# A change to a kernel

A Trainium2 kernel in Tile. Each change is traced through the code before it is run; then its result is given, and at the end why.

## The inputs

The reference program's inputs, by name, type and shape:

~~~text
x: float32 [16, 256, 256]
ctx_1024: float32 [16, 120, 256]
g_xattn: float32 [1]
g_ffn: float32 [1]
L0_xattn_pe: float32 [512, 64]
L0_xattn_W_in: float32 [256, 256]
L0_xattn_b_in: float32 [256]
L0_xattn_g_ln: float32 [256]
L0_xattn_beta_ln: float32 [256]
L0_xattn_Wp1: float32 [64, 320]
L0_xattn_bp1: float32 [320]
L0_xattn_Wp2: float32 [320, 256]
L0_xattn_bp2: float32 [256]
L0_xattn_a: float32 [1]
L0_xattn_g1: float32 [256]
L0_xattn_be1: float32 [256]
L0_xattn_W1a: float32 [256, 512]
L0_xattn_b1a: float32 [512]
L0_xattn_W1b: float32 [512, 256]
L0_xattn_b1b: float32 [256]
L0_xattn_g2: float32 [256]
L0_xattn_be2: float32 [256]
L0_xattn_W2a: float32 [256, 512]
L0_xattn_b2a: float32 [512]
L0_xattn_W2b: float32 [512, 256]
L0_xattn_b2b: float32 [256]
L0_ffn_Wm: float32 [256, 256]
L0_ffn_bm: float32 [256]
L0_ffn_expert_emb: float32 [32, 16]
L0_ffn_W1: float32 [16, 32, 128]
L0_ffn_b1: float32 [16, 128]
L0_ffn_W2: float32 [16, 128, 32]
L0_ffn_b2: float32 [16, 32]
L0_ffn_Wo: float32 [256, 256]
L0_ffn_bo: float32 [256]
~~~

## The kernel

This version passes the check below.

~~~python
from contextlib import ExitStack
from functools import partial
from itertools import chain
import concourse.bass as bass
import concourse.tile as tile
from concourse import mybir
from concourse.masks import make_identity
from concourse._compat import with_exitstack
FP = mybir.dt.float32
FR = mybir.dt.float32r
I32 = mybir.dt.int32
AF = mybir.ActivationFunctionType
ALU = mybir.AluOpType
AX = mybir.AxisListType
PSUM = bass.MemoryType.PSUM
DRAM = bass.MemoryType.DRAM
P = 128
B, L, D = 16, 256, 256
S = 120
SH = S // 2
LF = 512
DPOS = 64
DP1 = DPOS + D
DFF = 2 * D
NM = DFF // P
H, HD, E, I = 8, 32, 16, 128
NT = B * L // P
NB = 8
TB = 512
EPS = 1e-5
PW = 320
CH = 8
NK = D // CH
KST = 3 * HD + 2
GE = 2
AHEAD = 3
LOG2E = 1.4426950408889634
MAGIC = 1.5 * 2**23 + 127
EXP2 = (-0.00132646, 0.00967162, -0.05550735, 0.2402224, -0.69314698)
NH = 4
N1 = 4
BY_SCALAR = 8, 0, 0
FINISH = 8 * 3 * D
ROUTE = 8 * P + 12 * TB + 7 * TB + 4 * P
MLP = 8 * P + 24 * TB + 12 * NM * D
IDLE = 2 * TB
PARTS = 1, 1, 1
HALVES = ("turn", "first", "turn", "first"), ("conv", "second", "conv", "second")
SHARES = ("gpsimd", 0, 3), ("vector", 3, 2), ("vector", 5, 3)
AT = 5, 7, 9
SPARSE = 2
LAG = 2
LOAD = E + 2
LASTS = 20, 20
SWITCH = 20, 16
COLS, at = {}, 0
for name, n in (
    ("bp1", 3), ("bp2", 2), ("g1", 2), ("be1", 2), ("b1a", 4), ("g2", 2), ("be2", 2), ("b2a", 4),
    ("bm", 2), ("b2", 16), ("a", 1), ("g_xattn", 1), ("g_ffn", 1),
):
    COLS[name] = at
    at += n
NCOL = at
ROWS_Z = {n: i * D for i, n in enumerate(("b_in", "g_ln", "beta_ln"))}
ROWS = {n: i * D for i, n in enumerate(("b1b", "b2b", "bo"))}
NROW = 3 * D
@with_exitstack
def block_kernel(
    ctx: ExitStack, tc, x, ctx_t, pe_t, cols, rows_z, rows, W_in, Wp1, Wp2, W1a, W1b, W2a, W2b,
    Wm, emb, W1, b1, W2, Wo, out,
):
    nc = tc.nc
    dram = ctx.enter_context(tc.tile_pool(name="dram", bufs=1, space=DRAM))
    base = ctx.enter_context(tc.tile_pool(name="base", bufs=1))
    const = ctx.enter_context(tc.tile_pool(name="const", bufs=1))
    small = ctx.enter_context(tc.tile_pool(name="small", bufs=2))
    x_tiles = x.rearrange("(t p) d -> p t d", p=P)
    out_tiles = out.rearrange("(t p) d -> p t d", p=P)
    cv = const.tile([P, NCOL], FP, name="cv")
    ident = const.tile([P, P], FP, name="ident")
    rev = const.tile([P, E], FP, name="rev")
    Y = const.tile([P, NT, D], FP, name="Y")
    mv1 = const.tile([P, NT, 2], FP, name="mv1")
    mv2 = const.tile([P, NT, 2], FP, name="mv2")
    mv3 = const.tile([P, NT, 2], FP, name="mv3")
    def col(name, i=0, n=P):
        c = COLS[name] + i
        return cv[0:n, c : c + 1]
    def scalar(name, func):
        t = const.tile([P, 1], FP, name=f"s_{name}")
        nc.scalar.activation(t, col(name), func)
        return t
    def split(hi, lo, src, scale, eng=None):
        eng = eng or nc.vector
        eng.tensor_scalar(hi, src, scale, None, ALU.mult)
        nc.vector.scalar_tensor_tensor(lo, src, scale, hi.bitcast(FP), ALU.mult, ALU.subtract)
    def rsqrt_eps(name, v, n, parts=P, twice=False, pool=small):
        m = 2 * n if twice else n
        ve, r, t = (
            pool.tile([P, m], FP, name=f"{name}_{k}", tag=f"{name}_{k}", bufs=2)[0:parts]
            for k in ("ve", "r", "t")
        )
        nc.vector.tensor_scalar(ve[:, 0:n], v, EPS, None, ALU.add)
        if twice:
            nc.vector.tensor_scalar(ve[:, n:], v, 1 + EPS, EPS * EPS, ALU.mult, ALU.add)
        nc.vector.tensor_scalar(
            t.bitcast(I32), ve.bitcast(I32), 1, None, ALU.arith_shift_right
        )
        nc.vector.tensor_scalar(
            r.bitcast(I32), t.bitcast(I32), -1.0, float(0x5F3759DF), ALU.mult, ALU.add
        )
        for _ in range(3):
            nc.vector.scalar_tensor_tensor(t, r, -0.5, r, ALU.mult, ALU.mult)
            nc.vector.tensor_tensor(t, t, ve, ALU.mult)
            nc.vector.scalar_tensor_tensor(r, t, 1.5, r, ALU.add, ALU.mult)
        return r
    def stats(mv, i, src, parts=P):
        st = small.tile([P, 6], FP, name="bn", tag="bn", bufs=4)[0:parts]
        nc.vector.bn_stats(st, src)
        nc.vector.bn_aggr(mv[0:parts, i, :], st)
    def normed(dst, src, mv, t0, r, by_scalar):
        mean = mv[:, t0 : t0 + 4, 0]
        if by_scalar:
            off = small.tile([P, 4], FP, name="off", tag="off", bufs=4)
            nc.vector.scalar_tensor_tensor(off, mean, -1.0, r, ALU.mult, ALU.mult)
        for j in range(4):
            c = slice(j, j + 1)
            if by_scalar:
                nc.scalar.activation(
                    dst[:, j, :], src[:, j, :], AF.Identity, bias=off[:, c], scale=r[:, c]
                )
            else:
                nc.vector.tensor_scalar(
                    dst[:, j, :], src[:, j, :], mean[:, c], r[:, c], ALU.subtract, ALU.mult
                )
    def parted(dst, src, row, n):
        for j in range(0, 4, 4 // n):
            k = slice(j, j + 4 // n)
            nc.gpsimd.tensor_tensor(
                dst[:, k, :], src[:, k, :], row.unsqueeze(1).to_broadcast([P, 4 // n, D]), ALU.add
            )
    def three(out, pairs):
        n = len(pairs)
        for i, ((l_hi, l_lo), (r_hi, r_lo)) in enumerate(pairs):
            for j, (l, r) in enumerate(((l_hi, r_hi), (l_hi, r_lo), (l_lo, r_hi))):
                nc.tensor.matmul(
                    out=out, lhsT=l, rhs=r, start=(i == 0 and j == 0),
                    stop=(i == n - 1 and j == 2),
                )
    def shift_through(ps, w, be, b, dst):
        for m in range(NM):
            for k in range(2):
                nc.tensor.matmul(
                    out=ps[:, m : m + 1], lhsT=w[:, k, bass.ts(m, P)], rhs=col(be, k),
                    start=(k == 0), stop=(k == 1),
                )
            yield
        c = COLS[b]
        nc.vector.tensor_tensor(dst, ps[:, 0:NM], cv[:, c : c + NM], ALU.add)
    def pair(pool, name, shape, bufs=1):
        return tuple(
            pool.tile(shape, FR, name=f"{name}_{k}", tag=f"{name}_{k}", bufs=bufs)
            for k in ("hi", "lo")
        )
    places = [None]
    def turn(job, bank):
        places.append(places.pop(0))
        job.nt = places[0] or pair(base, "nt", [P, 2, TB])
        for k in range(2):
            ps = bank("turn")
            for j in range(4):
                nc.tensor.transpose(ps[:, bass.ts(j, P)], job.n[:, j, bass.ts(k, P)], ident)
            hi, lo = (t[:, k] for t in job.nt)
            nc.scalar.copy(hi, ps)
            nc.vector.tensor_tensor(lo, ps, hi.bitcast(FP), ALU.subtract)
            yield 4 * P
    def project(ps, job, w, m):
        hi, lo = job.nt
        c = bass.ts(m, P)
        three(ps, [((w[0][:, k, c], w[1][:, k, c]), (hi[:, k], lo[:, k])) for k in range(2)])
    behind = {}
    def first(job, bank, w, b, bh, by_table):
        job.s = []
        for m in range(NM):
            ps = bank("first")
            project(ps, job, w, m)
            hi, lo = pair(s_in[0], "s", [P, TB], s_in[1])
            job.s.append((hi, lo))
            f = base.tile([P, TB], FP, name="silu", tag="silu", bufs=2)
            if by_table:
                nc.scalar.activation(hi, ps, AF.Silu, bias=b[:, m : m + 1])
                behind["act"] = nc.scalar.activation(f, ps, AF.Silu, bias=b[:, m : m + 1])
            else:
                nc.scalar.activation(f, ps, AF.Tanh, bias=bh[:, m : m + 1], scale=0.5)
                nc.vector.tensor_scalar(f, f, 0.5, 0.5, ALU.mult, ALU.add)
                nc.vector.scalar_tensor_tensor(f, ps, b[:, m : m + 1], f, ALU.add, ALU.mult)
                nc.vector.tensor_copy(hi, f)
            eng = nc.vector if by_table and m >= NM // 2 else nc.gpsimd
            ins = eng.tensor_tensor(lo, f, hi.bitcast(FP), ALU.subtract)
            if eng is nc.gpsimd:
                behind["pool"] = ins
            yield 6 * TB
    def second(job, bank, v, done, wide):
        s = job.s
        def part(ps, j2, j, k, halves, whole):
            c = bass.ts(2 * j2 + j, P)
            for i, (l, r) in halves:
                nc.tensor.matmul(
                    out=ps[:, j, :], lhsT=s[k][l][:, c], rhs=v[r][:, k],
                    start=(k == 0 and i == 0 and not (whole and j)),
                    stop=(k == NM - 1 and i == 2 and not (whole and not j)),
                )
        halves = tuple(enumerate(((0, 0), (0, 1), (1, 0))))
        def two():
            return bank("second").rearrange("p (j d) -> p j d", j=2)
        if wide:
            both = [two(), two()]
            for k in range(NM):
                for h in (halves[:2], halves[2:]):
                    for j in range(4):
                        part(both[j // 2], j // 2, j % 2, k, h, True)
                if k < NM - 1:
                    yield
            for j2 in range(2):
                done(j2, both[j2])
            yield
            return
        for j2 in range(2):
            ps = two()
            for j in range(2):
                for k in range(NM):
                    part(ps, j2, j, k, halves, False)
                if j == 0:
                    yield 3 * NM * D
            done(j2, ps)
            yield 3 * NM * D
    class Mlp2:
        def __init__(self, i):
            self.i = i
        def norms(self):
            t0 = 4 * self.i
            for j in range(4):
                stats(mv2, t0 + j, Y[:, t0 + j, :])
            self.r = rsqrt_eps("r2", mv2[:, t0 : t0 + 4, 1], 4)
        def prep(self):
            t0 = 4 * self.i
            self.x = base.tile([P, 4, D], FP, name="xr", tag="xr")
            nc.sync.dma_start(self.x, x_tiles[:, t0 : t0 + 4, :])
            self.n = base.tile([P, 4, D], FP, name="n", tag="n")
            normed(self.n, Y[:, t0 : t0 + 4, :], mv2, t0, self.r, self.i < BY_SCALAR[1])
            nc.vector.scalar_tensor_tensor(
                self.x, Y[:, t0 : t0 + 4, :], tgx, self.x, ALU.mult, ALU.add
            )
            parted(self.x, self.x, tb2b, PARTS[0])
        def first(self, bank):
            return first(self, bank, w2, b2f, b2h, self.i < 2)
        def second(self, bank):
            t0 = 4 * self.i
            def done(j2, ps):
                y = Y[:, t0 + 2 * j2 : t0 + 2 * j2 + 2, :]
                nc.vector.scalar_tensor_tensor(
                    y, ps, tgx, self.x[:, 2 * j2 : 2 * j2 + 2, :], ALU.mult, ALU.add
                )
                for j in (t0 + 2 * j2, t0 + 2 * j2 + 1):
                    stats(mv3, j, Y[:, j, :])
            return second(self, bank, v2, done, self.i < 2)
    def exp(d, y, m, p):
        nc.vector.tensor_scalar(y, d, LOG2E, -126.0, ALU.mult, ALU.max)
        nc.vector.tensor_scalar(m, y, MAGIC, None, ALU.add)
        nc.vector.scalar_tensor_tensor(y, m, MAGIC, y, ALU.subtract, ALU.subtract)
        nc.vector.tensor_scalar(m.bitcast(I32), m.bitcast(I32), 23, None, ALU.logical_shift_left)
        nc.vector.tensor_scalar(p, y, EXP2[0], EXP2[1], ALU.mult, ALU.add)
        nc.vector.tensor_tensor(p, p, y, ALU.mult)
        for c in EXP2[2:]:
            nc.vector.scalar_tensor_tensor(p, p, c, y, ALU.add, ALU.mult)
        nc.vector.scalar_tensor_tensor(y, p, 1.0, m, ALU.add, ALU.mult)
    NG = 4 * H
    grp = [P, NG, E]
    g_d = {}
    class Route:
        def __init__(self, i):
            self.i = i
        def norms(self):
            t0 = 4 * self.i
            self.r = rsqrt_eps("r3", mv3[:, t0 : t0 + 4, 1], 4)
        def prep(self):
            t0 = 4 * self.i
            y = Y[:, t0 : t0 + 4, :]
            self.n = base.tile([P, 4, D], FP, name="n", tag="n")
            normed(self.n, y, mv3, t0, self.r, self.i < BY_SCALAR[2])
            parted(y, y, tbo, PARTS[2])
        def first(self, bank):
            self.t = pair(route, "t", [P, 2, TB])
            self.td = dram.tile([2, 2, HD, 4, TB], FP, name="t_d", tag="t_d", bufs=2)
            for q in range(2):
                hi, lo = (t[:, q] for t in self.t)
                ps = bank("first")
                project(ps, self, wm, q)
                nc.scalar.activation(hi, ps, AF.Identity, bias=col("bm", q))
                nc.vector.scalar_tensor_tensor(
                    lo, ps, col("bm", q), hi.bitcast(FP), ALU.add, ALU.subtract
                )
                for k, t in enumerate((hi, lo)):
                    nc.sync.dma_start(
                        self.td[q, k].rearrange("r h t -> h r t"), t.bitcast(FP)
                    )
                yield 6 * TB
        def second(self, bank):
            ps = bank("second")
            pairs = [((bd[0][:, q], bd[1][:, q]), tuple(t[:, q] for t in self.t)) for q in range(2)]
            three(ps, pairs)
            lgt = route.tile([P, TB], FP, name="gt", tag="gt")
            nc.scalar.copy(lgt, ps)
            lg = bank("turn")
            for j in range(4):
                nc.tensor.transpose(lg[:, bass.ts(j, P)], lgt[:, bass.ts(j, P)], ident)
            lg = lg.rearrange("p (j q n) -> p j q n", j=4, q=2)
            lg = lg.rearrange("p j q (g e) -> p (j q g) e", e=E)
            def t3(name):
                return route.tile(grp, FP, name=name, tag=name)
            def t2(name):
                return small.tile([P, NG], FP, name=name, tag=name)
            def wide(t):
                return t.unsqueeze(2).to_broadcast(grp)
            top = t2("top")
            nc.vector.tensor_reduce(top, lg, AX.X, ALU.max)
            d = t3("d")
            nc.vector.tensor_tensor(d, lg, wide(top), ALU.subtract)
            yield 7 * TB
            c, one = t3("c"), t3("one")
            ex = t3("ex")
            if self.i:
                exp(d, ex, c, one)
                yield
            else:
                nc.scalar.activation(ex, d, AF.Exp)
            revb = rev.unsqueeze(1).to_broadcast(grp)
            nc.vector.scalar_tensor_tensor(c, d, 0.0, revb, ALU.is_equal, ALU.mult)
            k1 = t2("k1")
            nc.vector.tensor_reduce(k1, c, AX.X, ALU.max)
            nc.vector.tensor_tensor(one, c, wide(k1), ALU.is_equal)
            yield
            nc.vector.scalar_tensor_tensor(d, one, -3e38, d, ALU.mult, ALU.add)
            nc.vector.tensor_reduce(top, d, AX.X, ALU.max)
            nc.vector.tensor_tensor(c, d, wide(top), ALU.is_equal)
            yield
            nc.vector.tensor_tensor(c, c, revb, ALU.mult)
            nc.vector.tensor_reduce(k1, c, AX.X, ALU.max)
            yield
            total = t2("total")
            nc.vector.tensor_reduce(total, ex, AX.X, ALU.add)
            rden = t2("rden")
            nc.vector.reciprocal(rden, total)
            nc.vector.tensor_tensor(d, c, wide(k1), ALU.is_equal)
            nc.gpsimd.tensor_tensor(one, one, d, ALU.add)
            nc.gpsimd.tensor_tensor(ex, ex, one, ALU.mult)
            nc.gpsimd.tensor_tensor(ex, ex, wide(rden), ALU.mult)
            self.ex = ex
            yield
            yield
        def last(self, bank):
            ex = self.ex
            ps = bank("turn")
            for j in range(4):
                nc.tensor.transpose(
                    ps[:, bass.ts(j, P)],
                    ex[:, 8 * j : 8 * j + 8, :].rearrange("p h e -> p (h e)"), ident,
                )
            gt = route.tile([P, TB], FP, name="gt", tag="gt")
            nc.vector.tensor_copy(gt, ps)
            gd = dram.tile([P, TB], FP, name="g_d", tag="g_d", bufs=2)
            nc.sync.dma_start(gd, gt)
            g_d[self.i] = gd
            yield 4 * P
    def some(gen, n=1):
        for _ in range(n):
            next(gen, None)
    def load_stacks(i, td):
        for q in range(2):
            t = stacks[(2 * i + q) % 3]
            for part, n in ((0, 2), (2 * HD, 1)):
                src = bass.AP(
                    tensor=td.tensor, offset=td.offset + 2 * q * HD * 4 * TB,
                    ap=[[4 * TB, n * HD], [1, 4 * TB]],
                )
                nc.sync.dma_start(
                    t[part : part + n * HD].rearrange("p h t -> p (h t)").bitcast(FP), src
                )
    with ExitStack() as ph:
        banks = {
            name: ph.enter_context(tc.tile_pool(name=f"b_{name}", bufs=2, space=PSUM))
            for name in ("turn", "first", "second", "conv")
        }
        def bank(name):
            return banks[name].tile([P, TB], FP, name=f"b_{name}", tag=f"b_{name}")
        early = ph.enter_context(tc.tile_pool(name="early", bufs=2, side="right"))
        s_in = early, NM + 2
        cst = ph.enter_context(ExitStack())
        conv_p = cst.enter_context(tc.tile_pool(name="conv_p", bufs=1, side="right"))
        front_st = ph.enter_context(ExitStack())
        front = front_st.enter_context(tc.tile_pool(name="front", bufs=1))
        zn = conv_p.tile([S, (D + 1) * B], FP, name="zn")
        w1 = tuple(early.tile([P, 2, DFF], FR, name=f"w1_{k}", bufs=1) for k in ("hi", "lo"))
        v1 = tuple(early.tile([P, NM, D], FR, name=f"v1_{k}", bufs=1) for k in ("hi", "lo"))
        filt_d = dram.tile([D, 2 * PW], FP, name="filt_d")
        xs, hankel = {}, {}
        bc = early.tile([P, NROW], FP, name="bc", bufs=1)
        def row(name):
            return bc[:, ROWS[name] : ROWS[name] + D]
        def load_x(i):
            xs[i] = early.tile([P, 4, D], FP, name="xb", tag="xb", bufs=3)
            queue = nc.gpsimd if 2 <= i <= N1 else nc.sync
            queue.dma_start(xs[i], x_tiles[:, 4 * i : 4 * i + 4, :])
        def hank_tile():
            return conv_p.tile([P, CH * L], FP, name="hk", tag="hk", bufs=NH)
        def load_hankel(n):
            t = hank_tile()[0:S].rearrange("p (c l) -> p c l", c=CH)
            for par in range(2):
                src = bass.AP(
                    tensor=filt_d.tensor,
                    offset=filt_d.offset + n * CH * 2 * PW + par * PW,
                    ap=[[1, SH], [2 * PW, CH], [1, L]],
                )
                nc.sync.dma_start(t[par * SH : (par + 1) * SH], src)
            hankel[n] = t
        def staged(src, k, n, queue):
            t = early.tile([P, 4 * D], FP, name="stage", tag="stage", bufs=2)
            t = t.rearrange("p (k n) -> p k n", n=n)[:, 0:k]
            queue.dma_start(t, src)
            return t
        f1, f2, *f3 = (hank_tile() for _ in range(NH))
        s1 = f1[:, 0 : 3 * LF].rearrange("p (m l) -> p m l", m=3)
        window = f1[:, 3 * LF :]
        pe_sb = f2[0:DPOS, 0:LF]
        wp1 = f2[0:DPOS, LF : LF + DP1]
        wp2 = f2[:, LF + DP1 : LF + DP1 + 3 * D].rearrange("p (m d) -> p m d", m=3)
        nc.sync.dma_start(cv, cols)
        nc.sync.dma_start(pe_sb, pe_t)
        nc.sync.dma_start(wp1, Wp1)
        nc.sync.dma_start(wp2[:, 0:2, :], Wp2[0 : 2 * P, :].rearrange("(c p) n -> p c n", p=P))
        nc.sync.dma_start(wp2[0:DPOS, 2, :], Wp2[2 * P : DP1, :])
        w_in = front.tile([P, 2, D], FP, name="w_in")
        nc.scalar.dma_start(w_in, W_in.rearrange("(c p) n -> p c n", p=P))
        ctx_r = ctx_t.rearrange("(c p) n -> p c n", p=P)
        ctx_sb = [
            t[:, 8 * S * g : 8 * S * (g + 1)].rearrange("p (c n) -> p c n", c=2)
            for t, g in ((f3[0], 0), (f3[0], 1), (f3[1], 0), (f3[1], 1))
        ]
        def load_ctx(g):
            nc.scalar.dma_start(ctx_sb[g], ctx_r[:, :, bass.ts(g, 4 * S)])
        load_ctx(0)
        bz = front.tile([P, 3 * D], FP, name="bz")
        nc.scalar.dma_start(bz, rows_z.partition_broadcast(P))
        load_x(0)
        for g in (1, 2, 3):
            load_ctx(g)
        w1a = staged(W1a.rearrange("(c p) n -> p c n", p=P), 2, DFF, nc.sync)
        nc.scalar.dma_start(bc, rows.partition_broadcast(P))
        w1b = staged(W1b.rearrange("(c p) n -> p c n", p=P), NM, D, nc.sync)
        load_x(1)
        for t, step, start in ((window, 1, 0), (rev, -1, E)):
            nc.gpsimd.iota(
                t, pattern=[[step, t.shape[1]]], base=start, channel_multiplier=0,
                allow_small_or_imprecise_dtypes=True,
            )
        make_identity(nc, ident)
        ones = front.tile([P, 8 * TB // P], FR, name="ones")
        nc.gpsimd.memset(ones.bitcast(FP), 1.0)
        nc.scalar.copy(ones, ones.bitcast(FP))
        unit = dram.tile([P, 8 * TB // P], FP, name="unit")
        nc.scalar.dma_start(unit, ones.bitcast(FP))
        pick = front.tile([2 * HD, S], FR, name="pick")
        nc.gpsimd.memset(pick.bitcast(FP), 0.0)
        for k in (0, HD):
            nc.gpsimd.memset(pick[k : k + 1].bitcast(FP), 1.0)
        nc.scalar.copy(pick, pick.bitcast(FP))
        b_in = front.tile([2 * HD, D], FR, name="b_in")
        nc.vector.tensor_copy(b_in, bz[0 : 2 * HD, 0:D])
        low = slice(HD, 2 * HD)
        nc.vector.tensor_tensor(b_in[low], bz[low, 0:D], b_in[low].bitcast(FP), ALU.subtract)
        nc.gpsimd.memset(zn[:, D * B :], 0.0)
        filt = front.tile([P, 2, 2, PW], FP, name="filt")
        nc.gpsimd.memset(filt, 0.0)
        ea = scalar("a", AF.Exp)
        tgx = scalar("g_xattn", AF.Tanh)
        tgf = scalar("g_ffn", AF.Tanh)
        nea = const.tile([P, 1], FP, name="nea")
        nc.vector.tensor_scalar(nea, ea, -1.0, None, ALU.mult)
        nc.scalar.activation(window, window, AF.Exp, scale=nea)
        for m, n in enumerate((P, P, DPOS)):
            ps = bank("second")
            nc.tensor.matmul(
                out=ps[0:n], lhsT=wp1[:, m * P : m * P + n], rhs=pe_sb, start=True, stop=True
            )
            nc.scalar.activation(s1[0:n, m, :], ps[0:n], AF.Silu, bias=col("bp1", m, n))
        for c in range(2):
            ps = bank("conv")
            for m, n in enumerate((P, P, DPOS)):
                nc.tensor.matmul(
                    out=ps, lhsT=wp2[0:n, m, bass.ts(c, P)], rhs=s1[0:n, m, :],
                    start=(m == 0), stop=(m == 2),
                )
            for par in range(2):
                nc.vector.scalar_tensor_tensor(
                    filt[:, c, par, SH - 1 + par : SH - 1 + par + LF // 2],
                    ps.rearrange("p (m r) -> p r m", r=2)[:, par, :],
                    col("bp2", c),
                    window.rearrange("p (m r) -> p r m", r=2)[:, par, :],
                    ALU.add, ALU.mult,
                )
            nc.sync.dma_start(
                filt_d[bass.ts(c, P), :], filt[:, c].rearrange("p r w -> p (r w)")
            )
        for n in range(NH):
            load_hankel(n)
        zn3 = zn[:, 0 : D * B].rearrange("s (d b) -> s b d", b=B)
        def zrow(name, n):
            o = ROWS_Z[name]
            return bz[0:S, o : o + D].unsqueeze(1).to_broadcast([S, n, D])
        class Context:
            def __init__(self, half):
                self.half = half
            def product(self):
                self.mv = front.tile([P, 8, 2], FP, name="mvz", tag="mvz", bufs=2)
                self.ps = []
                for t in range(4):
                    ps = bank(HALVES[self.half][t]).rearrange("p (j d) -> p j d", j=2)
                    self.ps.append(ps)
                    for j in range(2):
                        out = ps[0:S, j, :]
                        nc.tensor.matmul(out=out, lhsT=pick, rhs=b_in, start=True, stop=False)
                        for k in range(2):
                            nc.tensor.matmul(
                                out=out,
                                lhsT=ctx_sb[2 * self.half + t // 2][
                                    :, k, bass.ts(2 * (t % 2) + j, S)
                                ],
                                rhs=w_in[:, k, :], start=False, stop=(k == 1),
                            )
                    for j in range(2):
                        stats(self.mv, 2 * t + j, ps[0:S, j, :], S)
            def norm(self):
                mean, var = (self.mv[0:S, :, k] for k in range(2))
                rz = rsqrt_eps("rz", var, 8, S, pool=front)
                off = front.tile([P, 8], FP, name="offz", tag="offz", bufs=2)[0:S]
                nc.vector.scalar_tensor_tensor(off, mean, -1.0, rz, ALU.mult, ALU.mult)
                z = f3[self.half][0:S].rearrange("p (b d) -> p b d", d=D)
                for j in range(8):
                    c = slice(j, j + 1)
                    nc.scalar.activation(
                        z[:, j, :], self.ps[j // 2][0:S, j % 2, :], AF.Identity, bias=off[:, c],
                        scale=rz[:, c],
                    )
                for eng, j, n in SHARES:
                    eng = getattr(nc, eng)
                    part = z[:, j : j + n, :]
                    eng.tensor_tensor(part, part, zrow("g_ln", n), ALU.mult)
                    eng.tensor_tensor(
                        zn3[:, 8 * self.half + j : 8 * self.half + j + n, :], part,
                        zrow("beta_ln", n), ALU.add,
                    )
        done_k = 0
        done_b = 0
        class Mlp1:
            def __init__(self, i):
                self.i = i
            def norms(self):
                i = self.i
                if i + 1 < NB and i + 1 not in xs:
                    load_x(i + 1)
                self.x = xb = xs.pop(i)
                t0 = 4 * i
                for j in range(4):
                    stats(mv1, t0 + j, xb[:, j, :])
                var = mv1[:, t0 : t0 + 4, 1]
                self.r = rsqrt_eps("r1", var, 4, twice=True)
            def prep(self):
                i, t0, xb, both = self.i, 4 * self.i, self.x, self.r
                self.n = early.tile([P, 4, D], FP, name="n1", tag="n1")
                normed(self.n, xb, mv1, t0, both[:, 4:8], i >= BY_SCALAR[0])
                normed(xb, xb, mv1, t0, both[:, 0:4], True)
                parted(xb, xb, row("b1b"), PARTS[1])
            def first(self, bank):
                return first(self, bank, w1, b1f, None, True)
            def second(self, bank):
                def done(j2, ps):
                    nonlocal done_b
                    xb = self.x[:, 2 * j2 : 2 * j2 + 2, :]
                    t = 4 * self.i + 2 * j2
                    y = Y[:, t : t + 2, :]
                    d = done_k * CH
                    if d:
                        nc.vector.tensor_tensor(
                            xb[:, :, 0:d], ps[:, :, 0:d], xb[:, :, 0:d], ALU.add
                        )
                        nc.gpsimd.tensor_tensor(
                            y[:, :, 0:d], xb[:, :, 0:d], y[:, :, 0:d], ALU.mult
                        )
                    if d < D:
                        nc.vector.tensor_tensor(y[:, :, d:], ps[:, :, d:], xb[:, :, d:], ALU.add)
                    done_b += 1
                return second(self, bank, v1, done, True)
        y4 = Y.rearrange("p (b h) d -> p h b d", h=2)
        turned = {}
        def conv_mm(k):
            hk = hankel.pop(k)
            ps = bank("conv").rearrange("p (g l) -> p g l", g=2)
            for g in range(2):
                for c in range(4):
                    d = k * CH + 4 * g + c
                    nc.tensor.matmul(
                        out=ps[bass.ts(c, 2 * B), g, :], lhsT=zn[:, d * B : (d + 2) * B],
                        rhs=hk[:, 4 * g + c, :], start=True, stop=True,
                    )
            t = conv_p.tile([P, 2, L], FP, name="cvs", tag="cvs", bufs=2)
            nc.scalar.copy(t, ps)
            turned[k] = t
            if k + NH < NK:
                load_hankel(k + NH)
        def conv_turn(k):
            nonlocal done_k
            t = turned.pop(k)
            ps = bank("turn")
            for h in range(2):
                for g in range(2):
                    nc.tensor.transpose(
                        ps[:, bass.ts(2 * h + g, P)], t[:, g, bass.ts(h, P)], ident
                    )
            v = ps.rearrange("p (h d b) -> p h b d", h=2, d=CH)
            b = done_b
            for h in range(2):
                y = y4[:, h, :, bass.ts(k, CH)]
                if b:
                    nc.vector.tensor_tensor(y[:, 0:b], v[:, h, 0:b], y[:, 0:b], ALU.mult)
                if b < B:
                    nc.vector.tensor_copy(y[:, b:], v[:, h, b:B])
            done_k += 1
        def conv():
            for k in range(NK):
                conv_mm(k)
                if k:
                    conv_turn(k - 1)
                yield
            conv_turn(NK - 1)
            yield
        b1f, b2f, b2h = (const.tile([P, NM], FP, name=n) for n in ("b1f", "b2f", "b2h"))
        def folded(t, g, be, b, w, f):
            for _ in shift_through(bank("first"), t, be, b, f):
                yield
            for k in range(2):
                split(w[0][:, k], w[1][:, k], t[:, k], col(g, k))
        m0 = Mlp1(0)
        fold = folded(w1a, "g1", "be1", "b1a", w1, b1f)
        parts = Context(0), Context(1)
        m0.norms()
        m0.prep()
        parts[0].product()
        parts[0].norm()
        parts[1].product()
        _ = [0 for _ in turn(m0, bank)]
        some(fold, 9)
        parts[1].norm()
        nc.scalar.copy(v1[0], w1b)
        nc.gpsimd.tensor_tensor(v1[1], w1b, v1[0].bitcast(FP), ALU.subtract)
        for _ in m0.first(bank):
            pass
        tb2b = const.tile([P, D], FP, name="tb2b")
        nc.vector.tensor_scalar(tb2b, row("b2b"), tgx, None, ALU.mult)
        tbo = const.tile([P, D], FP, name="tbo")
        nc.vector.tensor_scalar(tbo, row("bo"), tgf, None, ALU.mult)
        front_st.close()
        late = ctx.enter_context(tc.tile_pool(name="late", bufs=1))
        w2 = pair(late, "w2", [P, 2, DFF])
        v2 = pair(late, "v2", [P, NM, D])
        def halves(parts, src):
            with tc.issue_after(behind["act"].ins):
                nc.scalar.copy(parts[0], src)
            with tc.issue_after(behind["pool"].ins):
                nc.gpsimd.tensor_tensor(parts[1], src, parts[0].bitcast(FP), ALU.subtract)
        def early_weights():
            t = staged(W2a.rearrange("(c p) n -> p c n", p=P), 2, DFF, nc.gpsimd)
            yield from folded(t, "g2", "be2", "b2a", w2, b2f)
            nc.vector.tensor_scalar(b2h, b2f, 0.5, None, ALU.mult)
            yield
            t = staged(W2b.rearrange("(c p) n -> p c n", p=P), NM, D, nc.gpsimd)
            halves(v2, t)
            yield
        def units(t):
            nc.sync.dma_start(
                t[3 * HD : KST].rearrange("p h t -> p (h t)").bitcast(FP),
                unit.rearrange("(r p) c -> r (p c)", r=2),
            )
        def late_weights():
            for t in stacks[:2]:
                units(t)
            t = staged(Wm.rearrange("(c p) n -> p c n", p=P), 2, D, nc.sync)
            halves(wm, t)
            t = early.tile([P, 4 * D], FP, name="stage", tag="stage", bufs=2)
            t = t.rearrange("p (q c) -> p q c", c=P)[:, 0:2]
            nc.gpsimd.memset(t, 0.0)
            for q in range(2):
                for g in range(4):
                    nc.sync.dma_start(t[bass.ts(g, HD), q, bass.ts(4 * q + g, E)], emb)
            halves(bd, t)
            yield
            for q in range(2):
                ee = slice(8 * q, 8 * q + 8)
                t = early.tile([P, 4 * D], FP, name="stage", tag="stage", bufs=2)
                t = t.rearrange("p (e i) -> p e i", i=I)[0:KST]
                for g in range(3):
                    nc.sync.dma_start(t[bass.ts(g, HD)], W1[ee].rearrange("e h i -> h e i"))
                for k in range(2):
                    nc.sync.dma_start(
                        t[3 * HD + k : 3 * HD + k + 1], b1[ee].unsqueeze(0)
                    )
                w = wst[0:KST, ee]
                low = slice(2 * HD, KST)
                top = slice(3 * HD, 3 * HD + 1)
                with tc.issue_after(behind["act"].ins):
                    nc.scalar.copy(w, t)
                yield
                with tc.issue_after(behind["pool"].ins):
                    nc.gpsimd.tensor_tensor(w[low], t[low], w[low].bitcast(FP), ALU.subtract)
                yield
                with tc.issue_after(behind["act"].ins):
                    nc.scalar.copy(w[top], t[top])
                yield
            t = staged(Wo.rearrange("(c p) n -> p c n", p=P), 2, D, nc.sync)
            halves(wo, t)
            nc.sync.dma_start(w2s, W2.rearrange("e i o -> i e o"))
            yield
        jobs = [m0] + [Mlp1(i) for i in range(1, NB)]
        route0 = Route(0)
        for n, job in zip(AT, (Mlp2(0), route0, Mlp2(1))):
            jobs.insert(n, job)
        side, weights = conv(), early_weights()
        since, every = 0, 1
        def mixed(gen, n=9):
            nonlocal since
            for _ in range(n):
                if next(gen, gen) is gen:
                    break
                since += 1
                if since % every == 0:
                    some(side)
                some(weights)
        jobs[1].norms()
        jobs[1].prep()
        for n, job in enumerate(jobs):
            nxt = jobs[n + 1 : n + 3]
            soon = nxt[1] if len(nxt) > 1 else None
            here = isinstance(soon, Mlp1) or (isinstance(soon, Mlp2) and n >= N1)
            if here:
                soon.norms()
            ahead = nxt[0].first(bank) if nxt else iter(())
            rest = job.second(bank)
            mixed(rest, 1)
            if nxt:
                mixed(turn(nxt[0], bank))
            for gen in (rest, ahead, rest, ahead):
                mixed(gen, 1)
            mixed(rest)
            if n == N1 - 1:
                some(side, NK + 1)
                cst.close()
                late2 = ctx.enter_context(tc.tile_pool(name="late2", bufs=1))
                route = ctx.enter_context(tc.tile_pool(name="route", bufs=1))
                wm = pair(late2, "wm", [P, 2, D])
                bd = pair(late2, "bd", [P, 2, P])
                wst = late2.tile([P, E, I], FR, name="wst")
                wo = pair(late2, "wo", [P, 2, D])
                w2s = late2.tile([I, E, HD], FP, name="w2s")
                stacks = [late2.tile([P, 4, TB], FR, name=f"stack{k}") for k in range(3)]
                places.append(tuple(stacks[2][:, 2 * k : 2 * k + 2] for k in range(2)))
                side, every = late_weights(), SPARSE
            if soon:
                if not here:
                    soon.norms()
                soon.prep()
            mixed(ahead)
            if n == AT[1] - 1:
                load_stacks(0, route0.td)
            if n == AT[1] + 1:
                mixed(route0.last(bank))
        some(side, 19)
        places[:] = [None]
        units(stacks[2])
    with ExitStack() as ph:
        def open_banks(name):
            pools.pop("aux", None)
            n = 2 if name == "aux" else 1
            pools[name] = sums.enter_context(tc.tile_pool(name=name, bufs=n, space=PSUM))
        pools = {
            name: ph.enter_context(tc.tile_pool(name=name, bufs=2, space=PSUM))
            for name in ("hps", "eo")
        }
        sums = ph.enter_context(ExitStack())
        third = None
        open_banks("aux")
        exps = ph.enter_context(tc.tile_pool(name="exps", bufs=1, side="right"))
        s_in = exps, NM
        combs, gates = {}, {}
        def bank(name):
            pool = pools.get("aux", pools["eo"])
            return pool.tile([P, TB], FP, name="aux", tag="eo" if pool is pools["eo"] else "aux")
        def load_gates(n):
            per = 2 * E // GE
            i, q, e = n // per, n % per // (E // GE), n % (E // GE) * GE
            t = exps.tile([P, GE, TB], FP, name="gates", tag="gates", bufs=4)
            src = bass.AP(
                tensor=g_d[i].tensor, offset=g_d[i].offset + (4 * q * E + e) * TB,
                ap=[[E * TB, 4], [0, HD], [1, GE * TB]],
            )
            nc.sync.dma_start(t.rearrange("p e t -> p (e t)"), src)
            gates[n] = t
        last = None
        def in_order(first, *others):
            nonlocal last
            with ExitStack() as st:
                if last is not None:
                    st.enter_context(tc.issue_after(last.ins))
                last = first()
            with tc.high_priority():
                for f in others:
                    with tc.issue_after(last.ins):
                        last = f()
        def hidden(i, q, e, g2):
            st = stacks[(2 * i + q) % 3]
            nonlocal third
            name = "hps"
            if third is not None:
                if third % 3 == 0:
                    name = "third"
                third += 1
            ps = pools[name].tile([I, 2, TB], FP, name=name, tag=name)
            def product(g):
                return nc.tensor.matmul(
                    out=ps[:, g, :], lhsT=wst[0:KST, e, :], rhs=st[0:KST, 2 * g2 + g, :],
                    start=True, stop=True,
                )
            in_order(*(partial(product, g) for g in range(2)))
            t = exps.tile([I, 2, TB], FP, name="hid", tag="hid", bufs=6)
            nc.scalar.activation(t, ps, AF.Gelu)
            return t
        def combine(n, i, q, e, hid):
            gs = gates[n // GE][:, e % GE, :]
            if e % GE == GE - 1:
                gates.pop(n // GE)
            eo = pools["eo"].tile([P, TB], FP, name="eo", tag="eo")
            def product(g):
                return nc.tensor.matmul(
                    out=eo[bass.ts(g, HD)], lhsT=w2s[:, e, :], rhs=hid[g // 2][:, g % 2, :],
                    start=True, stop=True,
                )
            in_order(*(partial(product, g) for g in range(4)))
            if e == 0:
                combs[i, q] = exps.tile([P, TB], FP, name="comb", tag="comb", bufs=2)
            comb = combs[i, q]
            to = comb if e == 0 else exps.tile([P, TB], FP, name="part", tag="part", bufs=2)
            nc.vector.scalar_tensor_tensor(to, eo, col("b2", e), gs, ALU.add, ALU.mult)
            if e:
                nc.gpsimd.tensor_tensor(comb, comb, to, ALU.add)
            if e == E - 1:
                high, low = combs[i, q] = pair(exps, "split", [P, TB], 2)
                nc.vector.tensor_copy(high, comb)
                eng = nc.gpsimd if i + 1 < NB else nc.vector
                eng.tensor_tensor(low, comb, high.bitcast(FP), ALU.subtract)
        def finish(i):
            comb = [combs.pop((i, q)) for q in range(2)]
            for j2 in range(2):
                t0 = 4 * i + 2 * j2
                ps = bank("second").rearrange("p (j d) -> p j d", j=2)
                for j in range(2):
                    c = bass.ts(2 * j2 + j, P)
                    three(ps[:, j, :], [
                        (tuple(t[:, c] for t in comb[q]), (wo[0][:, q], wo[1][:, q]))
                        for q in range(2)
                    ])
                yy = Y[:, t0 : t0 + 2, :]
                nc.vector.scalar_tensor_tensor(yy, ps, tgf, yy, ALU.mult, ALU.add)
                nc.sync.dma_start(out_tiles[:, t0 : t0 + 2, :], yy)
                yield FINISH // 2
        def pieces(i):
            if i:
                yield from finish(i - 1)
            beside = iter(())
            if i + 1 < NB:
                job = routes[i + 1] = Route(i + 1)
                job.norms()
                job.prep()
                yield from turn(job, bank)
                yield from job.first(bank)
                gates_of = job.second(bank)
                yield next(gates_of)
                beside = chain(gates_of, job.last(bank))
            if i + 2 < NB:
                job = Mlp2(i + 2)
                job.norms()
                job.prep()
                for w in chain(turn(job, bank), job.first(bank), job.second(bank)):
                    yield w + (next(beside, None) or 0)
            for w in beside:
                yield w or IDLE
        routes = {0: route0}
        per = 2 * E
        steps = [(i, q, e) for i in range(NB) for q in range(2) for e in range(E)]
        for n in range(AHEAD):
            load_gates(n)
        hids = {n: [hidden(*steps[n], g2) for g2 in range(2)] for n in range(LAG)}
        for n, step in enumerate(steps):
            i, s = n // per, n % per
            if i < NB - 1 and s in (0, SWITCH[i == NB - 2]) and n:
                sums.close()
                third = None if s == 0 else 0
                open_banks("aux" if s == 0 else "third")
            if s == 0:
                todo, used = pieces(i), 0
                whole = FINISH * (i > 0)
                if i + 1 < NB:
                    whole += ROUTE + (MLP if i + 2 < NB else 4 * IDLE)
            more = n + LAG < len(steps)
            if more:
                hids[n + LAG] = [hidden(*steps[n + LAG], 0)]
            while used * LASTS[i >= NB - 2] < whole * (s + 1):
                w = next(todo, None)
                if w is None:
                    break
                used += w
            if s == LOAD and i + 1 < NB:
                load_stacks(i + 1, routes[i + 1].td)
            combine(n, *step, hids.pop(n))
            if more:
                hids[n + LAG].append(hidden(*steps[n + LAG], 1))
            if n % GE == GE - 1 and n // GE + AHEAD < len(steps) // GE:
                load_gates(n // GE + AHEAD)
        some(finish(NB - 1), 3)
def kernel(**inputs):
    import numpy as np
    import concourse.bacc as bacc
    from concourse.bass_utils import run_bass_kernel_spmd
    given = {k: np.asarray(v) for k, v in inputs.items()}
    xa = {k[len("L0_xattn_") :]: v for k, v in given.items() if k.startswith("L0_xattn_")}
    ff = {k[len("L0_ffn_") :]: v for k, v in given.items() if k.startswith("L0_ffn_")}
    cols = np.zeros((P, NCOL), np.float32)
    def put(name, v):
        v = v.reshape(-1, v.shape[-1]) if v.ndim > 1 else v.reshape(-1, min(P, v.shape[0]))
        cols[: v.shape[1], COLS[name] : COLS[name] + v.shape[0]] = v.T
    put("bp1", xa["bp1"][: 2 * P])
    cols[: DP1 - 2 * P, COLS["bp1"] + 2] = xa["bp1"][2 * P :]
    for name in ("bp2", "g1", "be1", "b1a", "g2", "be2", "b2a"):
        put(name, xa[name])
    put("bm", ff["bm"])
    put("b2", np.tile(ff["b2"], (1, P // HD)))
    rows_z = np.concatenate([xa[k] for k in ("b_in", "g_ln", "beta_ln")])
    rows = np.concatenate([xa["b1b"], xa["b2b"], ff["bo"]])
    for name, v in (("a", xa["a"]), ("g_xattn", given["g_xattn"]), ("g_ffn", given["g_ffn"])):
        cols[:, COLS[name]] = v
    order = [2 * (SH - 1 - p) + par for par in range(2) for p in range(SH)]
    args = {
        "x": given["x"].reshape(B * L, D),
        "ctx_t": given["ctx_1024"][:, order, :].transpose(2, 0, 1).reshape(D, B * S),
        "pe_t": xa["pe"].T,
        "cols": cols,
        "rows_z": rows_z,
        "rows": rows,
        **{k: xa[k] for k in ("W_in", "Wp1", "Wp2", "W1a", "W1b", "W2a", "W2b")},
        "Wm": ff["Wm"],
        "emb": ff["expert_emb"],
        "W1": ff["W1"],
        "b1": ff["b1"],
        "W2": ff["W2"],
        "Wo": ff["Wo"],
    }
    nc = bacc.Bacc("TRN2", target_bir_lowering=False, num_devices=1)
    arrays, aps = {}, []
    for name, a in args.items():
        a = np.ascontiguousarray(a)
        arrays[f"in_{name}"] = a
        aps.append(
            nc.dram_tensor(
                f"in_{name}", a.shape, mybir.dt.from_np(a.dtype), kind="ExternalInput"
            ).ap()
        )
    aps.append(nc.dram_tensor("out_0", (B * L, D), FP, kind="ExternalOutput").ap())
    with tile.TileContext(nc, schedule_with_timeline_sim=True) as tc:
        block_kernel(tc, *aps)
    r = run_bass_kernel_spmd(nc, [arrays], core_ids=[0])
    return r.results[0]["out_0"].reshape(B, L, D)
~~~

## The check

Each version is built for the chip and then run in the instruction-level simulator with its race detector on. The run must end, and the outputs must be finite and agree with the reference within bounds. A version can fail by a data race, a semaphore race, a deadlock, NaN or inf, wrong values, a read of memory that it has not written, or a refusal by the build. The simulator fills memory that was never written with NaN and refuses most reads of bytes that still belong to an earlier tile. Tile gives a tile its slot at its first write; tiles of one tag take their slots in the order in which the code first writes them, while other ready work may be reordered; a deadlock over slots is found when the kernel is built.

## Change 1, to the kernel above

~~~diff
--- before.py
+++ after.py
@@ -47,7 +47,7 @@
 PARTS = 1, 1, 1
 HALVES = ("turn", "first", "turn", "first"), ("conv", "second", "conv", "second")
 SHARES = ("gpsimd", 0, 3), ("vector", 3, 2), ("vector", 5, 3)
-AT = 5, 7, 9
+AT = 5, 6, 8
 SPARSE = 2
 LAG = 2
 LOAD = E + 2
~~~

### Trace

1. The diff has one hunk: `AT = 5, 7, 9` becomes `AT = 5, 6, 8`. It moves the insert positions of `route0` and `Mlp2(1)` in `jobs`, and moves `n == AT[1] - 1` (load_stacks) from 6 to 5 and `n == AT[1] + 1` (last) from 8 to 7. Touched indirectly: `mv3`, `Y`, tags `n`, `xr`, `t`, `gt`, `stacks`, `wm`, `bd`. No shape, bank or pool size changes.

2. The old list: insert at 5, 7 and 9 gives m0 m1 m2 m3 m4 X0 m5 R0 m6 X1 m7 (X = Mlp2, R = Route). The new list: insert at 5 gives m0..m4 X0 m5 m6 m7; insert at 6 gives m0..m4 X0 R0 m5 m6 m7; insert at 8 gives m0..m4 X0 R0 m5 X1 m6 m7. Both have 11 jobs, so X0 stays at 5, R0 is at 6 and X1 at 8.

3. What trip n runs: `rest = job.second(bank)` for jobs[n], turn and first for jobs[n+1], then norms and prep for `soon`, which is jobs[n+2]. Trip 0: second of m0, first of m1, prep of m2. Trip 3: second of m3, first of m4, then conv is drained by `some(side, NK + 1)`, then X0 norms and prep. `here` is false because 3 >= N1 is false, so mv2 statistics come after the convolution. That is unchanged and sound.

4. Trip 4: second of m4, turn and first of X0, and `soon` is now R0. `here` is false for a Route, so `soon.norms()` runs after `mixed(rest)`, where rest is m4's second. Does R0's input exist there? `Route.norms` executes `rsqrt_eps("r3", mv3[:, t0 : t0 + 4, 1], 4)` with t0 = 0, whose first instruction is `tensor_scalar(ve[:, 0:n], v, EPS, ...)` reading columns 0..3 of `mv3`.

5. Who writes `mv3`? Only `stats(mv3, j, Y[:, j, :])` inside `done` of `Mlp2.second`. For j = 0..3 that is X0's second, which is traced at trip 5. `Mlp2.norms` writes `mv2`, Mlp1 writes `mv1`; there is no memset on `mv3`. So at trip 4 the tile has had no write under any name. In the old order R0 was `soon` at trip 5, after `mixed(rest)` had drained X0's second, which wrote all four entries. The suspicion holds.

6. Can reordering put the write first? The read precedes the write in the traced code, so the dependency recorded is write-after-read: the later `bn_aggr` must follow the read. No schedule supplies the values. The slot too is assigned only at a first write, which has not come.

7. `Route.prep` at trip 4 adds further damage. `normed(self.n, y, mv3, ...)` reads the mean of the same unwritten tile, and normalizes Y that X0 has not yet updated. `parted(y, y, tbo, PARTS[2])` adds the bias to Y[0:4], and X0's `done` at trip 5 then overwrites that Y with `scalar_tensor_tensor(y, ps, tgx, self.x...)`, losing `tbo`. X0's residual `self.x` was formed at trip 3, so it does not contain it. These would be wrong values, behind the unwritten read.

8. Tag `n` (bufs=1, base): X0's tile is read by turn at the start of trip 4, and R0's is written at its end. Code order is sound; R0's turn is at trip 5, then X1 preps at trip 6. Closed.

9. `wm` and `bd`: the first step of `late_weights` splits both. It runs at trip 4, within the first two counted mixed steps with every = 2. R0's first is at trip 5 and second at trip 6. Written in time.

10. `load_stacks(0, route0.td)` at n = 5 follows `mixed(ahead)`, where ahead is R0's first, so `td` exists. `route0.last` at n = 7 follows second at n = 6, which set `self.ex`. Both hold.

11. X1 at index 8: norms at trip 6 reads Y[4:8], whose m1 and conv results are finished by then; `xr` is rewritten after X0's done at trip 5. Sound.

12. The certain fault, on every schedule, is the read of `mv3` before anything writes it, at R0's norms in trip 4. The NaN it would spread and the lost bias come after it. The forecast is a read of never-written memory; NaN is the nearest alternative naming.

Verdict before the run: it reads memory that it has not written, or goes out of bounds (chance of passing: 2 in 100).

### Result

The version read memory that it had not written, or went out of bounds.

~~~text
RuntimeError: Attempt to read data for sbuf tensor mv3_72 (id: 12) accessed memory that's uninitialized
~~~

## Trying a fix

Steps 4 and 5 already found this fault: `mv3_72` is the tile `mv3`, read by `route0.norms()` at trip 4, while its columns 0 to 3 are first written by the second half of `Mlp2(0)` at trip 5. A repair must hold back both norms and prep until that half is traced; doing so keeps `AT = 5, 6, 8`.

~~~diff
--- before.py
+++ after.py
@@ -755,5 +755,9 @@
             ahead = nxt[0].first(bank) if nxt else iter(())
             rest = job.second(bank)
-            mixed(rest, 1)
+            tied = bool(nxt) and isinstance(job, Mlp2) and isinstance(nxt[0], Route)
+            mixed(rest, 9 if tied else 1)
+            if tied:
+                nxt[0].norms()
+                nxt[0].prep()
             if nxt:
                 mixed(turn(nxt[0], bank))
@@ -774,5 +778,5 @@
                 places.append(tuple(stacks[2][:, 2 * k : 2 * k + 2] for k in range(2)))
                 side, every = late_weights(), SPARSE
-            if soon:
+            if soon and not (isinstance(soon, Route) and isinstance(nxt[0], Mlp2)):
                 if not here:
                     soon.norms()
~~~

At trip 5 the four steps of the second half of `Mlp2(0)` are drained first, so `mv3` and `Y` are final before `route0` reads them and adds `tbo`, and `turn` then finds `self.n`. No tile or pool grows, tag `n` has already been read by the turn of `Mlp2(0)`, and the count of mixed steps stays the same. The remaining risk is a slot or ordering problem in the new job order, which looks small. Chance of passing: 90 in 100.

The patched version passed the check.

The run confirms that the order change clears the unwritten read and that the moved jobs fit; the patched version was not run on a chip. The patch cures the fault and keeps `AT = 5, 6, 8`. It gives up the interleaving of the turn and first half of `route0` with the second half of `Mlp2(0)`, which the dependency on `Y` and `mv3` largely rules out anyway. The two hunks were tested only together.

## Why change 1 failed

The rule comes from the code: a Route may be prepared only after the second half of its Mlp2 has been traced. The loop prepares two jobs ahead, so a distance of two places was enough, and the old 5 and 7 gave it. At a distance of one, the preparation has to wait inside the next trip.

A chip would be harmed too, by the code (not run): the variance and mean would be stale bytes, the Y normalized would lack the update of `Mlp2(0)`, and the added `tbo` would be overwritten.

The trace in hindsight. The forecast was right, and steps 4 and 5 decided it. Step 9 is false in "It runs at trip 4": `side, every = late_weights(), SPARSE` is set in trip 3, and the `mixed(ahead)` that follows there has two of the four yields of m4's `first` left, so with every = 2 the first step of `late_weights` runs in trip 3. Its conclusion that `wm` and `bd` come in time stands. For the same reason step 3 is false where it puts all of the `first` of m4 before the draining of the convolution in trip 3: its last two pieces come after that and after the preparation of `Mlp2(0)`. What step 3 concludes about `mv2` stands. The second fault, the lost `tbo` of step 7, is absent from the patched version, where `route0.prep` follows the update of Y; the failing run stopped at the read and does not show it.

To carry over. When job positions change in a loop that prepares a job two trips ahead, find the trip in which each preparation is traced and check that the producers of all that it reads, and every overwrite of what it updates in place that must come first, have been traced by then.
